# A change to a kernel

A Trainium2 kernel in raw Bass. Each change is traced through the code before it is run; then its result is given, and at the end why.

## The inputs

From the reference program:

~~~python
kernel_name = 'mk_macaron_d1_jaxref_r8_7b8864'
_drawn_inputs = setup_inputs
def setup_inputs(seed: int=0):
    np.random.seed(seed)
    _w = jnp.asarray
    def _L0_attn_setup():
        import jax, jax.numpy as jnp
        import numpy as np
        B, S, E, H, G = (2, 256, 256, 16, 4)
        D = E // H
        key = jax.random.key(seed)
        ks = jax.random.split(key, 7)
        scale = 1.0 / np.sqrt(E)
        x = jax.random.normal(ks[0], (B, S, E), dtype=jnp.float32)
        Wq = jax.random.normal(ks[1], (H, E, D), dtype=jnp.float32) * scale
        bq = jax.random.normal(ks[2], (H, D), dtype=jnp.float32) * 0.02
        Wk = jax.random.normal(ks[3], (G, E, D), dtype=jnp.float32) * scale
        bk = jax.random.normal(ks[4], (G, D), dtype=jnp.float32) * 0.02
        Wv = jax.random.normal(ks[5], (G, E, D), dtype=jnp.float32) * scale
        bv = jax.random.normal(ks[6], (G, D), dtype=jnp.float32) * 0.02
        return {'x': x, 'Wq': Wq, 'bq': bq, 'Wk': Wk, 'bk': bk, 'Wv': Wv, 'bv': bv}
    _L0_attn_in = _L0_attn_setup()
    def _L0_ffn_setup():
        import jax, jax.numpy as jnp
        import numpy as np
        H, I, E = (256, 512, 8)
        B, S = (2, 256)
        key = jax.random.key(seed)
        ks = jax.random.split(key, 5)
        scale = 0.02
        return {'hidden_states': jax.random.normal(ks[0], (B, S, H), dtype=jnp.float32), 'router_w': jax.random.normal(ks[1], (H, E), dtype=jnp.float32) * scale, 'gate_w': jax.random.normal(ks[2], (E, H, I), dtype=jnp.float32) * scale, 'up_w': jax.random.normal(ks[3], (E, H, I), dtype=jnp.float32) * scale, 'down_w': jax.random.normal(ks[4], (E, I, H), dtype=jnp.float32) * scale}
    _L0_ffn_in = _L0_ffn_setup()
    _d = {'L0_attn_x': _L0_attn_in['x'], 'L0_attn_Wq': _L0_attn_in['Wq'], 'L0_attn_bq': _L0_attn_in['bq'], 'L0_attn_Wk': _L0_attn_in['Wk'], 'L0_attn_bk': _L0_attn_in['bk'], 'L0_attn_Wv': _L0_attn_in['Wv'], 'L0_attn_bv': _L0_attn_in['bv'], 'L0_ffn_router_w': _L0_ffn_in['router_w'], 'L0_ffn_gate_w': _L0_ffn_in['gate_w'], 'L0_ffn_up_w': _L0_ffn_in['up_w'], 'L0_ffn_down_w': _L0_ffn_in['down_w']}
    _x0 = _d['L0_attn_x']
    _d['L0_attn_x'] = jax.random.normal(jax.random.fold_in(jax.random.key(seed), 1), (8, 256, 256), dtype=_x0.dtype)
    del _x0
    return _d
def setup_inputs(seed=0):
    import zlib
    import numpy as np
    out = dict(_drawn_inputs(seed))
    spreads = {}
    factors = {'L0_attn_bq': 8.0,
     'L0_attn_bk': 8.0,
     'L0_ffn_router_w': 4.376,
     'L0_ffn_gate_w': 4.08,
     'L0_ffn_up_w': 4.045,
     'L0_ffn_down_w': 4.043}
    for name, (base, spread) in spreads.items():
        noise = np.random.default_rng([zlib.crc32(name.encode()), seed]).standard_normal(out[name].shape)
        drawn = base * np.exp(spread * noise) if base else spread * noise
        out[name] = jnp.asarray(drawn.astype(out[name].dtype))
    for name, factor in factors.items():
        out[name] = (out[name] * factor).astype(out[name].dtype)
    return out
~~~

## The kernel

This version passes the check below. Parts that the changes do not touch are left out, as marked.

~~~python
from contextlib import ExitStack
import concourse.bass as bass
import numpy as np
from concourse import mybir
F32 = mybir.dt.float32
BF16 = mybir.dt.bfloat16
I32 = mybir.dt.int32
ALU = mybir.AluOpType
ACT = mybir.ActivationFunctionType
AX = mybir.AxisListType
P = 128
B, S, H = 8, 256, 256
T = B * S
NT = T // P
C = H // P
TB = S // P
NE, I = 8, 512
# ... lines 18 to 23 left out
NP = 2 * NE + 1
# ... lines 25 to 28 left out
NH, NG, D = 16, 4, 16
HG = NH // NG
# ... lines 31 to 34 left out
Q_PART = (0, 0, 0, 2, 1, 1)
K_PART = (2, 1, 0, 0, 0, 1)
KROWS = len(Q_PART) * D
EARLY = 3
WARM = 10
# ... lines 40 to 45 stand in the diff
NV = 11
XG, OB, QB, VB = NE, 4, 3, 4
FIRST_B = (5, 6)
FIRST = 5
STAGE = 8
SLOTS = 4
# ... lines 52 to 54 left out
FINAL = B - 1
NQV = 4
QW = 64
NQB = S // QW
LATE = NH // 4 * B - 7
# ... lines 60 to 62 left out
CONSTB = {"identb": P, "before": P, "ones": P, "iota": P, "toks": NT * 2, "mask": HG * P}
CONSTB_AT = dict(zip(CONSTB, np.cumsum([0] + list(CONSTB.values())[:-1]).tolist()))
CONSTB_N = sum(CONSTB.values())
# ... lines 66 to 71 stand in the diff
    return p == MIX or p >= NP
def mixed_before(p):
    return (p > MIX) + max(p - NP, 0)
def constants():
# ... lines 76 to 78 left out
    def put(a, at, name, v):
        v = np.asarray(v, np.float32).reshape(-1, np.asarray(v).shape[-1])
        a[:, at[name]:at[name] + v.shape[1]] = v
# ... lines 82 to 100 left out
    half = np.arange(QW)
    put(b, CONSTB_AT, "mask", np.tile(np.where(half[None, :] > half[:, None], NEG, 0.0), (P // QW, HG * P // QW)))
    return f, b
def macaron(nc, x, wq, bq, wkv, bk, bv, router, wall, constf, constb, onerow,
            out):
    with ExitStack() as ctx:
        def sb(name, shape, dt=F32):
            return ctx.enter_context(nc.sbuf_tensor(name, shape, dt))
        def sem(name):
            return ctx.enter_context(nc.semaphore(name))
# ... lines 111 to 122 left out
        bk_s = sb("bk_s", [NG * D, 1])
# ... lines 124 to 169 left out
        half = QB * NH * S // 2
# ... lines 171 to 183 left out
        qp = views["qp"].rearrange("p a b c -> p (a b c)").bitcast(BF16).rearrange(
            "p (r k i m q) -> p r k i m q", r=2, k=3, i=NQB, m=2)
        stage = area[:, half:half + NQ * WE].rearrange("p (q n) -> p q n", q=NQ)
        avg = area[:, 0:P]
        zeros = PTf[:, 4 * I:5 * I]
        def part(at, *shape):
# ... lines 190 to 202 left out
        k32 = sb("k32", [NG * D, S])
# ... lines 204 to 206 left out
        Qs = area[:, 0:half].bitcast(BF16).rearrange("p (r h i n) -> p r h i n", r=QB, h=NH // 2, i=NQB)
        Ks = area[:, half:full].bitcast(BF16).rearrange("p (r h s) -> p r h s", r=QB, h=NG)
        V = sb("V", [P, VB, TB, NG, 2 * D])
        mxa = sb("mxa", [P, 2, NH // 2, NQB])
        nmx = sb("nmx", [P, NH // 2, NQB], BF16)
        mT = sb("mT", [NH // 2 * NQB, P], BF16)
# ... lines 213 to 215 left out
        OT = sb("OT", [P, 2, S])
        wide = xnrT[:].rearrange("p c s -> p (c s)")[:, 0:C * SLOTS * 32].rearrange("p (c q n) -> p c q n", c=C, q=SLOTS)
# ... lines 218 to 220 left out
        at = sb("at", [P, TB, HG * D])
        bank = [ctx.enter_context(nc.psum_tensor(f"bank{i}", [P, 512], F32)) for i in range(8)]
# ... lines 223 to 225 left out
        def cstb(name):
            return cb[:, CONSTB_AT[name]:CONSTB_AT[name] + CONSTB[name]]
        ident, identb = cst("ident"), cstb("identb")
        rsf = rs[:].bitcast(F32)
        s_x = [sem(f"s_x{b}") for b in range(B)]
        s_cf = sem("s_cf")
        s_wr = sem("s_wr")
        s_cb = sem("s_cb")
# ... lines 234 to 240 stand in the diff
        s_const = sem("s_const")
        s_one = sem("s_one")
        dve = sem("dve")
        pool = sem("pool")
        s_st = [sem(f"s_st{k}") for k in range(3)]
# ... lines 246 to 251 left out
        s_ls = sem("s_ls")
# ... lines 253 to 281 left out
        a_kv = sem("a_kv")
        a_q32 = sem("a_q32")
        a_k32 = sem("a_k32")
        a_v = sem("a_v")
        a_vt = sem("a_vt")
        a_vp = sem("a_vp")
        a_qh = sem("a_qh")
# ... lines 289 to 294 stand in the diff
        a_nm = sem("a_nm")
        a_mp = sem("a_mp")
        a_ms = sem("a_ms")
        a_mq = [sem(f"a_mq{i}") for i in range(QB)]
        a_st = sem("a_st")
        a_e = sem("a_e")
# ... lines 301 to 304 left out
        a_x3 = sem("a_x3")
# ... lines 306 to 321 left out
        def ln_stats(k, i, seen):
# ... lines 323 to 331 left out
            nc.vector.tensor_scalar(rs[:, t0:t1], hv[:, t0:t1], -1.0, RSQRT_MAGIC,
                                    ALU.mult, ALU.add).then_inc(s_st[k], 1)
# ... lines 334 to 373 left out
        def ln_newton(k, i, seen, eng=nc.gpsimd):
            t0, t1 = tiles(k, i)
            v, r, n = ve[:, t0:t1], rsf[:, t0:t1], nw[:, t0:t1]
            eng.wait_ge(s_st[k], i + 1)
# ... lines 378 to 398 left out
        def round_stats_done(b, seen):
            nc.vector.wait_ge(a_x3, NG * B if b == FINAL else NG * b)
# ... lines 401 to 413 left out
        def round_guess(b, seen):
            nc.vector.wait_ge(dve, seen[0])
            nc.vector.tensor_scalar(of_round(rs[:], b), of_round(hv[:], b), -1.0, RSQRT_MAGIC,
                                    ALU.mult, ALU.add).then_inc(s_st[2], 1)
# ... lines 418 to 420 left out
        def round_newton(b, seen, *part):
            eng, steps = (nc.vector, newton_dve) if b == FINAL else (nc.gpsimd, newton)
            eng.wait_ge(s_st[2], b + 1)
# ... lines 424 to 430 left out
        def ln_apply(b, eng=nc.vector, which=range(TB)):
            done, n = (s_rs[1], 1 + (b >= 1) + (b >= 2)) if b < 5 else (s_rs[2], b - 4)
            eng.wait_ge(done, n)
            if b >= 2:
                eng.wait_ge(s_xp[1], b - 1)
                eng.wait_ge(s_xn, TB * b)
            for i in which:
                t = TB * b + i
                eng.tensor_scalar(xn[:, b % 2, i, :], xt[:, t, :], mv[:, t, 0:1], rsf[:, t:t + 1],
                                  ALU.subtract, ALU.mult).then_inc(s_xn, 1)
        def ln_transpose(k, b, ps):
            if k == 0:
                nc.tensor.wait_ge(s_x[b], 16)
            elif k == 1:
                nc.tensor.wait_ge(s_xn, TB * (b + 1))
            else:
                nc.tensor.wait_ge(a_x3, NG * (b + 1))
            src = xn[:, b % 2] if k == 1 else xt[:, TB * b:TB * b + TB]
            o = ps[:].rearrange("p (c s) -> p c s", c=C)
            for i in range(TB):
                for c in range(C):
                    last = nc.tensor.transpose(o[:, c, i * P:(i + 1) * P],
                                               src[:, i, c * P:(c + 1) * P], ident)
            last.then_inc(s_xp[k], 1)
        def ln_evacuate(k, b, ps):
            nc.scalar.wait_ge(s_xp[k], b + 1)
            dst = xnT[:, b % 2] if k < 2 else xnrT[:]
            nc.scalar.copy(dst, ps[:].rearrange("p (c s) -> p c s", c=C)).then_inc(s_xs[k], 1)
# ... lines 459 to 465 stand in the diff
        def centre_dve():
            v = nc.vector
            v.wait_ge(s_wc, 1)
# ... lines 469 to 472 left out
            v.tensor_copy(wide[:, :, 0, 0:NE], wrc[:]).then_inc(s_wc, 1)
        def spread_router(p):
            p.wait_ge(s_wc, 3)
            for q in range(1, SLOTS):
                p.tensor_copy(wide[:, :, q, NE * q:NE * q + NE], wrc[:]).then_inc(s_wc, 1)
        def round_of(b):
            return next(i for i, (b0, b1) in enumerate(LOGIT_ROUNDS) if b0 <= b < b1)
        def logits_first(b):
# ... lines 481 to 486 left out
            elif i == 0:
# ... lines 488 to 510 left out
        def logits(b, ps):
            pe = nc.tensor
            pe.wait_ge(s_xs[2], b + 1)
            for i in range(TB):
                for c in range(C):
                    last = pe.matmul(ps[:, i * NE:(i + 1) * NE], xnrT[:, c, i * P:(i + 1) * P],
                                     wrc[:, c, :], start=(c == 0), stop=(c == C - 1))
            last.then_inc(s_lp[1], 1)
        def logits_copy(b, ps):
            a = nc.scalar
            a.wait_ge(s_lp[1], b + 1)
            a.copy(lg[:, TB * b:TB * b + TB], ps[:, 0:TB * NE].rearrange("p (t e) -> p t e", e=NE)).then_inc(s_ls, 1)
        def route_scale(l, phase):
# ... lines 524 to 529 left out
            else:
                v.wait_ge(s_ls, t1 // TB)
# ... lines 532 to 540 left out
        def rows_written(eng, phase):
            if phase == 0:
                eng.wait_ge(s_rowa, 16 * BA)
            else:
                eng.wait_ge(s_rowb, 16 * (B - BA))
        def write_rows(eng, b):
            eng.wait_ge(a_x3, NG * (b + 1))
# ... lines 548 to 696 left out
        def warm(n=WARM, ps=bank[3]):
            for i in range(n):
                nc.tensor.matmul(ps[:], identb, cstb("mask"), start=True, stop=True)
        def first_ranks_pe(l, ranks, counts):
            pe = nc.tensor
            pe.wait_ge(s_oh[l], 1)
            first_counts_pe(counts)
            n = TA * NE
            o2 = oh[:].rearrange("p t e -> p (t e)")[:, 0:n]
            pe.matmul(ranks[:, 0:n], cstb("before"), o2, start=True, stop=False)
            for s in range(1, TA):
                last = pe.matmul(ranks[:, s * NE:n], cstb("ones"), o2[:, 0:n - s * NE],
                                 start=False, stop=(s == TA - 1))
            last.then_inc(s_ra[l], 1)
# ... lines 711 to 714 left out
        def first_slots_pe(l, ps):
            pe = nc.tensor
            for t in range(TA):
                if t == 0:
                    pe.wait_ge(s_ja[l], 2)
                if t == TA // 2:
                    pe.wait_ge(s_ja[l], 3)
                last = pe.matmul(ps[:, 0:NV * NE], R1[:, t, :], V1[:, t].rearrange("p k e -> p (k e)"),
                                 start=(t == 0), stop=(t == TA - 1))
            last.then_inc(s_sa[l], 1)
# ... lines 725 to 745 left out
        def tiles_over(eng, l):
            eng.wait_ge(s_us[l], 3)
# ... lines 748 to 895 left out
        def ffn_down(l, n, off):
# ... lines 897 to 904 left out
            for i in range(IC):
                at = 2 * C * I + i * H
                if n == MIX:
                    for q in range(NQ):
                        last = pe.matmul(y[SUB * q:SUB * q + SUB, :], hT[:, n % 2, i, SUB * q:SUB * q + SUB],
                                         stage[:, q, at:at + H], start=(i == 0), stop=(i == IC - 1),
                                         tile_position=(0, SUB * q))
                else:
                    last = pe.matmul(y, hT[:, n % 2, i, :],
                                     W[:, bass.ds(off + at, H)] if mixed(n) else W[:, off + at:off + at + H],
                                     start=(i == 0), stop=(i == IC - 1))
            last.then_inc(f_y[l], 1)
        def further_pe(l, j, used, off):
            pe = nc.tensor
            if j == 2 * NE + NO:
                closing_pe(l, j, off)
# ... lines 921 to 926 stand in the diff
                if mixed(j - 1):
                    ffn_transpose_hidden(l, j - 1)
# ... lines 929 to 949 stand in the diff
            for j in range(NP):
                if j == 0:
                    ffn_transpose(l, 0)
                    if l == 0:
                        warm(2, bank[2])
                    else:
                        ln_transpose(2, B - 1, bank[4])
# ... lines 957 to 964 left out
                if j + 1 < NP:
# ... lines 966 to 968 left out
                if l == 1 and j == 0:
                    logits(B - 1, bank[7])
# ... lines 971 to 977 left out
        def ffn_act(l):
            a = nc.scalar
            def copy_tile(n):
# ... lines 981 to 983 left out
                a.copy(xT[:, n % 2], bank[5][:, 0:H].rearrange("p (c s) -> p c s", c=C)).then_inc(f_xs[l], 1)
# ... lines 985 to 1103 left out
        def a_proj_q(b, ps=(bank[7], bank[7]), halves=(0, 1)):
            pe = nc.tensor
            if 0 in halves:
                pe.wait_ge(s_xs[1], b + 1)
            for m in halves:
                for c in range(C):
                    last = pe.matmul(ps[m][:, m * S:(m + 1) * S], wq_s[:, c, m * P:(m + 1) * P],
                                     xnT[:, b % 2, c, :], start=(c == 0), stop=(c == C - 1))
                last.then_inc(a_q, 1)
        def a_proj_kv(b, ps=bank[6]):
            for c in range(C):
                last = nc.tensor.matmul(ps[:, 0:S], wkv_s[:, c, :], xnT[:, b % 2, c, :],
                                        start=(c == 0), stop=(c == C - 1))
            last.then_inc(a_kv, 1)
        def a_vt_act(b, ps=bank[6]):
            a = nc.scalar
            a.wait_ge(a_kv, b + 1)
            if b >= 1:
                a.wait_ge(a_vp, b)
            a.copy(vT[NG * D:P], ps[NG * D:P, 0:S]).then_inc(a_vt, 1)
        def a_vt_pe(b, ps=bank[6]):
            nc.tensor.wait_ge(a_vt, b + 1)
            nc.tensor.wait_ge(a_k32, b + 1)
            for i in range(TB):
                last = nc.tensor.transpose(ps[:, S + i * NG * D:S + (i + 1) * NG * D],
                                           vT[NG * D:P, i * P:(i + 1) * P], ident[NG * D:P, NG * D:P])
            last.then_inc(a_vp, 1)
        def a_split_act(b, ps=(bank[7], bank[7])):
            a = nc.scalar
            if b >= 1:
                a.wait_ge(a_qr, 2 * b)
# ... lines 1135 to 1138 left out
            last.then_inc(a_q32, 1)
# ... lines 1140 to 1142 left out
        def a_high_q(b):
            a = nc.scalar
            if b >= 2:
                a.wait_ge(a_qs[(b - 2) % QB], stacks_written(b - 2))
            a.wait_ge(a_q32, b + 1)
            a.copy(qp[:, b % 2, 0], q32[:]).then_inc(a_qh, 1)
        def a_high_k(b):
            a = nc.scalar
            a.wait_ge(a_k32, b + 1)
            a.copy(kp[:, b % 2, 0], k32[:]).then_inc(a_qh, 1)
        def a_split_act3(b):
            a = nc.scalar
            a.wait_ge(a_qr, 2 * b + 1)
            a.copy(qp[:, b % 2, 1], qr[:]).then_inc(a_qm, 1)
            a.wait_ge(a_qr, 2 * b + 2)
            a.copy(kp[:, b % 2, 1], kr[:]).then_inc(a_qm, 1)
        def a_split_dve(b, ps=bank[6]):
            a_split_k(b, ps)
            a_split_v(b, ps)
        def a_split_k(b, ps=bank[6]):
            v = nc.vector
            v.wait_ge(a_kv, b + 1)
# ... lines 1165 to 1170 stand in the diff
            v.tensor_tensor(V[:, b % VB, :, :, 0:D],
                            ps[:, S:S + TB * NG * D].rearrange("p (t g d) -> p t g d", t=TB, g=NG),
                            bv_s[:].rearrange("p (g d) -> p g d", g=NG).unsqueeze(1).to_broadcast([P, TB, NG, D]),
                            ALU.add).then_inc(a_v, 1)
# ... lines 1175 to 1177 left out
        def a_rest_q(b, v=nc.vector):
            v.wait_ge(a_qh, 2 * b + 1)
            if b >= 1:
                v.wait_ge(a_ql, 2 * b)
            v.tensor_tensor(qr[:], q32[:], qp[:, b % 2, 0], ALU.subtract).then_inc(a_qr, 1)
        def a_rest_k(b, v=nc.vector):
            v.wait_ge(a_qh, 2 * b + 2)
            v.tensor_tensor(kr[:], k32[:], kp[:, b % 2, 0], ALU.subtract).then_inc(a_qr, 1)
        def a_split_dve3(b, v=nc.vector):
            v.wait_ge(a_qm, 2 * b + 1)
            v.tensor_tensor(qp[:, b % 2, 2], qr[:], qp[:, b % 2, 1], ALU.subtract).then_inc(a_ql, 1)
            v.wait_ge(a_qm, 2 * b + 2)
            v.tensor_tensor(kp[:, b % 2, 2], kr[:], kp[:, b % 2, 1], ALU.subtract).then_inc(a_ql, 1)
        def a_stack_q(eng, b, part):
            r = b % QB
            if b >= QB and part == 0:
                eng.wait_ge(a_st, 3 * NG * (b - QB + 1))
            eng.wait_ge((a_qh, a_qm, a_ql)[part], 2 * b + 1)
# ... lines 1196 to 1250 stand in the diff
            if b >= 1:
                v.wait_ge(a_mp, b)
            v.tensor_scalar(nmx[:], mxa[:, b % 2], -1.0, None, ALU.mult).then_inc(a_nm, 1)
        def a_neg_pe(b):
            pe = nc.tensor
            pe.wait_ge(a_nm, b + 1)
            pe.transpose(bankm[0:NH // 2 * NQB, 0:P], nmx[:].rearrange("p h i -> p (h i)"), identb).then_inc(a_mp, 1)
        def a_neg_copy(b):
            v = nc.vector
            v.wait_ge(a_mp, b + 1)
            if b >= 1:
                v.wait_ge(a_mq[(b - 1) % QB], 16 * ((b - 1) // QB + 1))
            v.tensor_copy(mT[:], bankm[0:NH // 2 * NQB, 0:P]).then_inc(a_ms, 1)
        def a_scores(n, u):
            pe = nc.tensor
            b, g = divmod(n, NG)
            r = b % QB
            if g == 0 and u == 0:
                pe.wait_ge(a_mq[r], 16 * (b // QB + 1))
            if n >= 1:
                pe.wait_ge(a_e, 3 * (n - 1) + u + 1)
            i0, k0 = ((0, 0), (2, 0), (2, P))[u]
            for h in range(2):
                o = bank[u][:, h * S:(h + 1) * S].rearrange("p (m i q) -> p i m q", m=2, i=2)
                last = pe.matmul(o, Ks[0:KROWS + 1, r, g, k0:k0 + P],
                                 Qs[0:KROWS + 1, r, 2 * g + h, i0:i0 + 2].rearrange("p i (m q) -> p i m q", m=2),
                                 start=True, stop=True)
            last.then_inc(a_st, 1)
        def a_exp(n, u):
# ... lines 1280 to 1283 left out
            a.activation(PT[:, n % 2, u * 512:(u + 1) * 512], bank[u][:], ACT.Exp,
                         scale=D ** -0.5).then_inc(a_e, 1)
# ... lines 1286 to 1292 left out
        def a_values(n):
            pe = nc.tensor
            b, g = divmod(n, NG)
            pe.wait_ge(a_pm, 2 * n + 2)
            pe.wait_ge(a_v, b + 1)
            if n >= 1:
                pe.wait_ge(a_os, n)
            c0 = (n % 2) * S
            early = PT[:, n % 2, 0:1024].rearrange("p (u h q) -> p h u q", u=2, h=HG)
            for h in range(HG):
                pe.matmul(bank[5][32 * h:32 * h + 32, c0:c0 + S].rearrange("p (u q) -> p u q", u=2),
                          V[:, b % VB, 0, g, :], early[:, h], start=True, stop=False, tile_position=(0, 32 * h))
            for h in range(HG):
                last = pe.matmul(bank[5][32 * h:32 * h + 32, c0 + P:c0 + S], V[:, b % VB, 1, g, :],
                                 PT[:, n % 2, 1024 + h * P:1024 + (h + 1) * P], start=False, stop=True,
                                 tile_position=(0, 32 * h))
            last.then_inc(a_o, 1)
        def a_values_copy(n):
# ... lines 1311 to 1314 left out
            a.copy(OT[:, n % 2, :], bank[5][:, (n % 2) * S:(n % 2) * S + S]).then_inc(a_os, 1)
        def heads_bank(n):
            return bank[3] if n >= LATE and n % 2 else bank[7]
        def a_heads_pe(n):
            pe = nc.tensor
            pe.wait_ge(a_os, n + 1)
            if n > LATE:
                pe.wait_ge(a_x3, n - 1)
            elif n == LATE:
                pe.wait_ge(a_am, 3 * NG * B)
            elif n >= 1:
                pe.wait_ge(a_x3, n)
            for i in range(TB):
                last = pe.transpose(heads_bank(n)[:, i * P:(i + 1) * P], OT[:, n % 2, i * P:(i + 1) * P], ident)
            last.then_inc(a_ot, 1)
# ... lines 1330 to 1338 left out
        def a_heads_add(n, seen):
            b, g = divmod(n, NG)
            nc.vector.wait_ge(dve, seen[0])
            xs = xt[:, TB * b:TB * b + TB, HG * D * g:HG * D * (g + 1)]
            nc.vector.tensor_tensor(xs, xs, at[:], ALU.add).then_inc(a_x3, 1)
        def owners(n):
# ... lines 1345 to 1347 left out
            v.tensor_scalar(own[:, n % 2, 0:P], cstb("iota"), tok, None, ALU.is_equal)
            v.tensor_scalar(own[:, n % 2, P:S], cstb("iota"), float(P), tok, ALU.add, ALU.is_equal).then_inc(s_own, 1)
        def rest_pe(n, first):
            pe = nc.tensor
            pe.wait_ge(s_own, n - (NP - 2) + 1)
            pe.wait_ge(f_o[0], n + 1)
            for i in range(TB):
                last = pe.matmul(bank[0][:, i * H:(i + 1) * H], own[:, n % 2, i * P:(i + 1) * P], ob[:, n % OB, :],
# ... lines 1356 to 1358 left out
        def rest_dve(seen):
            v = nc.vector
            v.wait_ge(s_x[0], 32)
# ... lines 1362 to 1367 stand in the diff
        @block.sync
        def _(sp):
            for b in range(B):
                sp.dma_start(xt[:, TB * b:TB * b + TB, :],
                             x[S * b:S * b + S, :].rearrange("(t p) f -> p t f", p=P)).then_inc(s_x[b], 16)
            def load_expert(e):
                n = WE // 3
                for m in range(3):
                    sp.dma_start(W[:, e * WE + m * n:e * WE + (m + 1) * n],
# ... lines 1377 to 1379 left out
            for e in range(EARLY, NE):
                sp.wait_ge(s_pace, e - EARLY + 1)
                load_expert(e)
            for dst, src in ((wq_s[:], wq.rearrange("(c p) e -> p c e", p=P)),
                             (wkv_s[:], wkv.rearrange("(c p) e -> p c e", p=P)),
                             (bq_s[:], bq), (bk_s[:], bk), (bv_s[:], bv)):
                sp.dma_start(dst, src).then_inc(s_aw, 16)
            sp.wait_ge(s_most, 1)
            sp.wait_ge(f_up[0], MIX + 1)
            for b in range(B):
                if b == 1:
                    sp.wait_ge(s_fin[0], 1)
# ... lines 1392 to 1408 stand in the diff
            a_stack_k(sp, 2, 2)
            for b in range(B):
                if b + 1 < B:
                    a_max_row(sp, b + 1)
                if b + 3 < B:
                    a_stack(sp, b + 3)
        @block.gpsimd
        def _(p):
            seen = [0]
            p.memset(wide, 0.0).then_inc(s_const, 1)
            nc.gpsimd.memset(V[:], 0.0).then_inc(s_const, 1)
            p.wait_ge(s_const, 2)
            nc.gpsimd.memset(V[:, :, :, :, D:D + 1], 1.0).then_inc(s_const, 1)
            p.wait_ge(s_const, 3)
            spread_router(p)
            zero_rows(p)
            ffn_pool(0, seen)
            ln_newton(1, 1, seen)
# ... lines 1427 to 1433 stand in the diff
            for n in range(NG * B):
                if n + 1 < NG * B:
                    a_mask(n + 1)
                b, g = divmod(n, NG)
                if g < TB and b + 4 < B:
                    ln_apply(b + 4, p, (g,))
# ... lines 1440 to 1443 left out
                if n == LATE - 2:
                    round_newton(B - 3, seen, (0, 1))
                if n == LATE - 1:
                    round_newton(B - 3, seen, (2,))
                if LATE + 2 <= n < LATE + 5:
                    round_newton(B - 2, seen, (n - LATE - 2,))
            ffn_pool(1, seen)
        @block.scalar
        def _(a):
# ... lines 1453 to 1467 left out
            ln_evacuate(1, 0, PRO_T[0])
            a_split_act(0, PRO_Q[0])
            a_high_q(0)
            a_vt_act(0, PRO_KV[0])
            a_high_k(0)
            a_split_act3(0)
            a_stack_k(a, 0, 0)
            a_stack_k(a, 0, 1)
            ln_evacuate(1, 1, PRO_T[1])
            a_split_act(1, PRO_Q[1])
            a_vt_act(1, PRO_KV[1])
            a_high_q(1)
            a_high_k(1)
            ln_evacuate(1, 2, PRO_T[2])
# ... lines 1482 to 1492 stand in the diff
            for n in range(NG * B):
                b, g = divmod(n, NG)
                more = n + 1 < NG * B
                prep = b + 3 < B
                if more:
# ... lines 1498 to 1502 left out
                if more:
# ... lines 1504 to 1509 left out
                if prep and g == 0:
                    a_split_act(b + 3)
                    a_vt_act(b + 3)
                if g == 3 and b >= 1:
                    logits_copy(b - 1, bank[6])
                if n == LATE:
# ... lines 1516 to 1518 left out
            write_rows(a, B - 1)
            ffn_act(1)
        @block.vector
# ... lines 1522 to 1528 stand in the diff
                    centre_dve()
            ln_stats(0, 0, seen)
            ln_newton(0, 0, seen, v)
# ... lines 1532 to 1554 left out
            ln_apply(0)
# ... lines 1556 to 1561 left out
            a_split_k(0, PRO_KV[0])
# ... lines 1563 to 1565 left out
            ln_apply(1)
            for t in range(t1 - TB, t1):
                ln_sums(1, t, seen)
            ln_stats(1, 2, seen)
# ... lines 1570 to 1600 stand in the diff
                    round_stats_done(b, seen)
                if g == 1 and prep:
# ... lines 1603 to 1610 stand in the diff
                    a_split_dve2(b + 3)
                if g == 1 and b + 1 < B:
# ... lines 1613 to 1620 stand in the diff
                    a_neg_dve(b + 1)
                if g == 0 and b + 5 < B:
                    round_stats_next(b, seen)
                if g == 2 and b < B - 2:
                    round_guess(b, seen)
                if n == LATE:
                    route_scale(1, 0)
                    round_stats(B - 2, seen)
                if n == LATE + 1:
                    route_choice(1, 0, seen, (0, 1))
                if n == LATE + 2:
                    route_choice(1, 0, seen, (2,))
                    first_values(1, seen)
                if n == LATE + 3:
                    first_ranks(1, seen, bank[4])
                if n == LATE + 5:
# ... lines 1637 to 1643 left out
        def _(pe):
            pe.wait_ge(s_zero, 1)
# ... lines 1646 to 1648 left out
            for b in range(B):
                if b >= 2:
                    pe.wait_ge(s_xs[0], b - 1)
                ln_transpose(0, b, bank[6 + b % 2])
                if b == 0:
                    centre_pe()
                elif b == BA + 1:
# ... lines 1656 to 1661 left out
                if b == BA + 1:
                    pe.wait_ge(s_cb, 16)
                    first_ranks_pe(0, bank[5], bank[1])
                if b == B - 1:
                    first_slots_pe(0, bank[1])
            logits_first(B - 1)
            warm(WARM_WAIT // 2, bank[2])
# ... lines 1669 to 1761 stand in the diff
    a = {k: np.asarray(v) for k, v in inputs.items()}
    cf, cbf = constants()
    import ml_dtypes
    wq = a["L0_attn_Wq"].reshape(NH // 2, 2, H, D).transpose(2, 1, 3, 0).reshape(H, -1)
    bq = a["L0_attn_bq"].reshape(NH // 2, 2, D).transpose(1, 2, 0).reshape(2, P)
    arrays = {
        "x": a["L0_attn_x"].reshape(T, H),
        "wq": np.ascontiguousarray(wq),
        "bq": np.ascontiguousarray(bq.T),
        "wkv": np.concatenate([a["L0_attn_Wk"].transpose(1, 2, 0).reshape(H, -1),
                               a["L0_attn_Wv"].transpose(1, 0, 2).reshape(H, -1)], 1),
        "bk": np.ascontiguousarray(a["L0_attn_bk"].T).reshape(NG * D, 1),
        "bv": np.ascontiguousarray(np.broadcast_to(a["L0_attn_bv"].reshape(1, -1), (P, NG * D))),
# ... lines 1775 to 1778 left out
        "onerow": np.ones((1, QB * NG * S), ml_dtypes.bfloat16),
# ... lines 1780 to 1783 left out
    out = nc.dram_tensor("out", (T, H), F32, kind="ExternalOutput").ap()
# ... lines 1785 to 1787 left out
~~~

## The check

Each version is built for the chip and then run in the instruction-level simulator with its race detector on. The run must end, and the outputs must be finite and agree with the reference within bounds. A version can fail by a data race, a semaphore race, a deadlock, NaN or inf, wrong values, a read of memory that it has not written, or a refusal by the build. The simulator fills memory that was never written with NaN and refuses most reads of bytes that still belong to an earlier tile. The race detector takes semaphore waits and drains, with what follows from them, as order. Queue order serves between TensorE's matmuls and transposes, except in the row-tile case below; on another engine it does not order a compute instruction's write after an earlier compute instruction's read, whatever the distance. It also counts as data races, when nothing orders them, two engines on one PSUM bank and 32-partition quadrant, reads included; two matmuls from different row tiles of one tiling mode into one bank and quadrant; and two Pool instructions in which different Q7 cores both read or both write the same 16 partitions, the cores being counted from each operand's start partition. A wait on an engine's compute instruction covers its earlier compute instructions. Most reads of SBUF or PSUM bytes last written under another tensor's name are refused, padding included.

## Change 1, to the kernel above

~~~diff
--- before.py
+++ after.py
@@ -40,6 +40,9 @@
 WARM_ARM = 8
 WARM_REST = 6
 DOUBLE = 5
+FIRST_HALF = 2 * NG
+AHEAD = NG + 3
+SCORES = 3 * NG + 3
 WARM_FRONT = 7
 WARM_WAIT = 12
 PHASE_TILES = ((0, TA), (TA, NT))
@@ -66,6 +69,15 @@
 def split_partitions(a, n):
     (row, p), *cols = a.ap
     return bass.AP(a.tensor, a.offset, [[row * (p // n), n], [row, p // n], [1, int(np.prod([c for _, c in cols]))]])
+def chunk(n):
+    if n < FIRST_HALF:
+        return divmod(n, 2)
+    if n < 3 * NG:
+        return n - FIRST_HALF, 2
+    return divmod(n, 3)
+def chunks(n, u):
+    at = 3 * (n + AHEAD) + u
+    return range(at, at + 1) if at < 3 * NG * B else ()
 def tile_of(p):
     return p if p < MIX or p >= NP else 2 * NE if p == MIX else p - 1
 def mixed(p):
@@ -234,7 +246,6 @@
         s_zero = sem("s_zero")
         s_lt = sem("s_lt")
         s_lc = sem("s_lc")
-        s_avg = sem("s_avg")
         s_wc = sem("s_wc")
         s_aw = sem("s_aw")
         s_w = [sem(f"s_w{e}") for e in range(NE)]
@@ -289,6 +300,7 @@
         a_qr = sem("a_qr")
         a_qm = sem("a_qm")
         a_ql = sem("a_ql")
+        a_qa = sem("a_qa")
         a_qs = [sem(f"a_qs{i}") for i in range(QB)]
         a_a = sem("a_a")
         a_am = sem("a_am")
@@ -459,7 +471,7 @@
         def centre_pe():
             pe = nc.tensor
             pe.wait_ge(s_wr, 16)
-            pe.wait_ge(s_avg, 1)
+            pe.wait_ge(s_zero, 2)
             for c in range(C):
                 last = pe.matmul(bank[5][:, 0:NE], avg, wr[:, c, :], start=(c == 0), stop=(c == C - 1))
             last.then_inc(s_wc, 1)
@@ -921,6 +933,8 @@
                 return
             with pe.If(used <= j - NP):
                 closing_pe(l, j, off)
+                if l == 0 and j == NP:
+                    attention_pe()
             with pe.Else():
                 at_j = weights_at(j - NP)
                 ffn_transpose(l, j)
@@ -929,21 +943,15 @@
                 ffn_gate_up(l, j, at_j)
                 ffn_down(l, j - 1, off)
                 further_pe(l, j + 1, used, at_j)
+                if l == 0 and j == NP:
+                    attention_pe()
         def closing_pe(l, j, off):
-            pe = nc.tensor
             if mixed(j - 1):
                 ffn_transpose_hidden(l, j - 1)
             ffn_down(l, j - 1, off)
             if l == 0:
                 rest_pe(j - 2, True)
                 rest_pe(j - 1, False)
-                warm(WARM_ARM)
-                pe.wait_ge(s_st[1], 1)
-                warm(WARM_REST)
-                pe.wait_ge(s_aw, 16 * 5)
-                ln_transpose(1, 0, PRO_T[0])
-                a_proj_q(0, PRO_Q[0])
-                a_proj_kv(0, PRO_KV[0])
         def ffn_pe(l):
             pe = nc.tensor
             offs = [(tile_of(j) % NE) * WE for j in range(NP)]
@@ -1165,6 +1173,11 @@
             if b >= 1:
                 v.wait_ge(a_qr, 2 * b)
             v.tensor_scalar(k32[:], ps[0:NG * D, 0:S], bk_s[:], None, ALU.add).then_inc(a_k32, 1)
+        def a_keys_act(b, ps):
+            a = nc.scalar
+            a.wait_ge(a_kv, b + 1)
+            a.wait_ge(a_qr, 2 * b)
+            a.activation(k32[:], ps[0:NG * D, 0:S], ACT.Identity, bias=bk_s[:]).then_inc(a_k32, 1)
         def a_split_v(b, ps=bank[6]):
             v = nc.vector
             v.wait_ge(a_vp, b + 1)
@@ -1196,55 +1209,63 @@
             third = qp[:, b % 2, part].rearrange("p i m q -> p (i m q)")
             for k in [k for k, q in enumerate(Q_PART) if q == part]:
                 eng.dma_start(Qs[k * D:k * D + D, r].rearrange("d h i n -> d (h i n)"), third).then_inc(a_qs[r], 16)
+        def a_first_q(eng, part, half):
+            i0 = NQB // 2 * (1 - half)
+            eng.wait_ge((a_qh, a_qm, a_ql)[part], 1)
+            third = qp[:, 0, part, i0:i0 + NQB // 2].rearrange("p i m q -> p (i m q)")
+            for k in [k for k, q in enumerate(Q_PART) if q == part]:
+                eng.dma_start(Qs[k * D:k * D + D, 0, :, i0:i0 + NQB // 2].rearrange("d h i n -> d h (i n)"),
+                              third).then_inc((a_qa, a_qs[0])[half], 16)
         def a_stack_k(eng, b, part):
             r = b % QB
             eng.wait_ge((a_qh, a_qm, a_ql)[part], 2 * b + 2)
             third = kp[:, b % 2, part]
             for k in [k for k, q in enumerate(K_PART) if q == part]:
-                eng.dma_start(Ks[k * D:k * D + D, r].rearrange("d g s -> d (g s)"), third).then_inc(a_qs[r], 16)
+                eng.dma_start(Ks[k * D:k * D + D, r].rearrange("d g s -> d (g s)"), third).then_inc(
+                    a_qs[r] if b else a_qa, 16)
         def a_stack(sp, b):
             for part in range(3):
                 a_stack_q(sp, b, part)
                 a_stack_k(sp, b, part)
         def stacks_written(b):
-            return 16 * (len(Q_PART) + len(K_PART)) * (b // QB + 1)
+            n = 16 * (len(Q_PART) + len(K_PART))
+            return n * (b // QB) + (16 * len(Q_PART) if b % QB == 0 else n)
         def a_max_row(sp, b):
             r = b % QB
             sp.wait_ge(a_ms, b + 1)
             sp.dma_start(Qs[KROWS:KROWS + 1, r].rearrange("o h i n -> o (h i n)"), mT[:]).then_inc(a_mq[r], 16)
-        def a_max_pe(m, u):
-            pe = nc.tensor
+        def a_max_pe(n):
+            pe = nc.tensor
+            m, u = chunk(n)
             b, g = divmod(m, NG)
             r = b % QB
-            if g == 0 and u == 0:
+            if n == 0:
+                pe.wait_ge(a_qa, 16 * (len(Q_PART) + len(K_PART)))
+            elif n == FIRST_HALF or b > 0 and g == 0 and u == 0:
                 pe.wait_ge(a_qs[r], stacks_written(b))
-            n = 3 * m + u
             if n >= 2:
                 pe.wait_ge(a_am, n - 1)
             o = bank[3 + n % 2]
-            blocks = ((3, 0, 2 * P),), ((2, 0, 2 * P), (0, 3 * QW, 2 * P)), ((1, 0, P),)
             for h in range(2):
-                for i, at, step in blocks[u]:
+                for i, at in (((3, 0),), ((2, 0),), ((1, 0), (0, 2 * QW)))[u]:
                     w = QW * (i + 1)
-                    pe.matmul(o[:, h * step + at:h * step + at + w], Qs[0:KROWS, r, 2 * g + h, i, :],
+                    pe.matmul(o[:, 2 * P * h + at:2 * P * h + at + w], Qs[0:KROWS, r, 2 * g + h, i, :],
                               Ks[0:KROWS, r, g, 0:w], start=(h == 0 and at == 0), stop=False)
-            diagonal = (slice(3 * QW, 4 * QW), slice(2 * QW, 4 * QW), slice(QW, 2 * QW))[u]
-            wide = (2 * P, 2 * P, P)[u]
-            n = diagonal.stop - diagonal.start
-            pe.matmul(o[:, 0:2 * wide].rearrange("p (h k) -> p h k", h=2)[:, :, diagonal], identb,
-                      cstb("mask")[:, 0:2 * n].rearrange("p (h k) -> p h k", h=2),
+            diagonal = (slice(3 * QW, 4 * QW), slice(2 * QW, 3 * QW), slice(QW, 3 * QW))[u]
+            w = diagonal.stop - diagonal.start
+            pe.matmul(o[:].rearrange("p (h k) -> p h k", h=2)[:, :, diagonal], identb,
+                      cstb("mask")[:, 0:2 * w].rearrange("p (h k) -> p h k", h=2),
                       start=False, stop=True).then_inc(a_a, 1)
-        def a_max_dve(m, u):
-            v = nc.vector
+        def a_max_dve(n):
+            v = nc.vector
+            m, u = chunk(n)
             b, g = divmod(m, NG)
-            n = 3 * m + u
             v.wait_ge(a_a, n + 1)
-            o = bank[3 + n % 2][:, 0:(2 * S, 2 * S, S)[u]].rearrange("p (h k) -> p h k", h=2)
+            o = bank[3 + n % 2][:].rearrange("p (h k) -> p h k", h=2)
             out = mxa[:, b % 2, 2 * g:2 * g + 2]
-            if u == 1:
-                v.tensor_reduce(out[:, :, 0], o[:, :, 3 * QW:4 * QW], AX.X, ALU.max)
-                o = o[:, :, 0:3 * QW]
-            v.tensor_reduce(out[:, :, (3, 2, 1)[u]], o, AX.X, ALU.max).then_inc(a_am, 1)
+            if u == 2:
+                v.tensor_reduce(out[:, :, 0], o[:, :, 2 * QW:3 * QW], AX.X, ALU.max)
+            v.tensor_reduce(out[:, :, 3 - u], o[:, :, 0:(4 - u) * QW], AX.X, ALU.max).then_inc(a_am, 1)
         def a_neg_dve(b):
             v = nc.vector
             v.wait_ge(a_am, 3 * NG * (b + 1))
@@ -1362,6 +1383,105 @@
             v.wait_ge(s_rest, 1)
             first = xt[:, 0:TB, :]
             link(v.tensor_tensor(first, first, bank[0][:].rearrange("p (t f) -> p t f", t=TB), ALU.add), seen)
+        def attention_pe():
+            pe = nc.tensor
+            warm(WARM_ARM)
+            pe.wait_ge(s_st[1], 1)
+            warm(WARM_REST)
+            pe.wait_ge(s_aw, 16 * 5)
+            ln_transpose(1, 0, PRO_T[0])
+            a_proj_q(0, PRO_Q[0])
+            a_proj_kv(0, PRO_KV[0])
+            warm(WARM_REST)
+            pe.wait_ge(a_qr, 2)
+            warm(WARM_REST)
+            ln_transpose(1, 1, PRO_T[1])
+            a_vt_pe(0, PRO_KV[0])
+            warm(2)
+            a_proj_q(1, PRO_Q[1])
+            a_proj_kv(1, PRO_KV[1])
+            pe.wait_ge(s_one, 16)
+            for n in range(3 * AHEAD):
+                a_max_pe(n)
+                if n == 0:
+                    a_vt_pe(1, PRO_KV[1])
+                if n == 3:
+                    ln_transpose(1, 2, PRO_T[2])
+                if n == 5:
+                    pe.wait_ge(a_q32, 1)
+                    a_proj_q(2, PRO_Q[2], (0,))
+                if n == 7:
+                    a_proj_q(2, PRO_Q[2], (1,))
+                if n == 9:
+                    pe.wait_ge(a_v, 1)
+                    pe.wait_ge(a_k32, 1)
+                    a_proj_kv(2, PRO_KV[2])
+                if n >= 3 * NG - 2:
+                    warm(2, bank[0])
+                if n == 3 * NG - 1:
+                    a_neg_pe(0)
+                    a_vt_pe(2, PRO_KV[2])
+                if n == 3 * NG + 1:
+                    pe.wait_ge(a_q32, 3)
+                    ln_transpose(1, 3, PRO_T[3])
+                if n == SCORES:
+                    warm(3, bank[0])
+                    pe.wait_ge(a_v, 3)
+                    for i in range(3):
+                        a_scores(0, i)
+            for n in range(NG * B):
+                b, g = divmod(n, NG)
+                if n + 1 < NG * B:
+                    a_scores(n + 1, 0)
+                for c in chunks(n, 0):
+                    a_max_pe(c)
+                if n + 1 < NG * B:
+                    a_scores(n + 1, 1)
+                if g == 1 and b + 3 < B:
+                    a_vt_pe(b + 3)
+                if g == 2 and b >= 1:
+                    pe.wait_ge(a_ms, min(b + 2, B))
+                    if b >= 2:
+                        pe.wait_ge(s_ls, b - 1)
+                    ln_transpose(2, b - 1, bank[6])
+                if g == 3 and b >= 1:
+                    logits(b - 1, bank[6])
+                for c in chunks(n, 1):
+                    a_max_pe(c)
+                if n + 1 < NG * B:
+                    a_scores(n + 1, 2)
+                if g == 1:
+                    if b >= 2:
+                        pe.wait_ge(s_ls, b - 1)
+                    pe.wait_ge(a_v, min(b + 4, B))
+                    if b + 1 < B:
+                        a_neg_pe(b + 1)
+                a_values(n)
+                for c in chunks(n, 2):
+                    a_max_pe(c)
+                if g == 0 and b + 3 < B:
+                    if n >= 2:
+                        pe.wait_ge(a_x3, n - 1)
+                    a_proj_q(b + 3)
+                    a_proj_kv(b + 3)
+                if g == 0 and b == B - 3:
+                    pe.wait_ge(s_ls, b - 1)
+                    warm(5, bank[6])
+                if n == LATE + 2:
+                    first_ranks_pe(1, bank[4], bank[4][:, P:])
+                if n == LATE + 4:
+                    first_slots_pe(1, bank[4][:, P:])
+                if n >= 1:
+                    pe.wait_ge(a_q32, min(b + 4, B))
+                    a_heads_pe(n - 1)
+                if g == 3 and b + 4 < B:
+                    pe.wait_ge(a_ms, b + 2)
+                    if b >= 1:
+                        pe.wait_ge(s_ls, b)
+                    ln_transpose(1, b + 4, bank[6])
+            a_heads_pe(NG * B - 1)
+            pe.wait_ge(s_ls, B - 1)
+            ffn_pe(1)
         PRO_T = (bank[6], bank[0], bank[6], bank[7])
         PRO_Q = ((bank[7], bank[4]), (bank[1], bank[1]), (bank[7], bank[7]))
         PRO_KV = (bank[5], bank[2], bank[5])
@@ -1392,17 +1512,21 @@
                 sp.dma_start(xt[:, TB * b:TB * b + TB, :],
                              x2d[S * b:S * b + S, :].rearrange("(t p) f -> p t f", p=P)).then_inc(s_x[b], 16)
             sp.dma_start(Ks[KROWS:KROWS + 1].rearrange("o r g s -> o (r g s)"), onerow).then_inc(s_one, 16)
-            a_stack_q(sp, 0, 0)
-            a_stack_q(sp, 0, 1)
-            a_stack_q(sp, 0, 2)
+            a_first_q(sp, 0, 0)
+            a_first_q(sp, 1, 0)
+            a_first_q(sp, 2, 0)
             a_stack_k(sp, 0, 2)
+            a_first_q(sp, 0, 1)
+            a_first_q(sp, 1, 1)
+            a_first_q(sp, 2, 1)
             a_stack_q(sp, 1, 0)
             a_stack_q(sp, 1, 1)
             a_stack_k(sp, 1, 1)
             a_stack_q(sp, 1, 2)
             a_stack_k(sp, 1, 2)
+            a_max_row(sp, 0)
             a_stack_q(sp, 2, 0)
-            a_max_row(sp, 0)
+            a_stack_k(sp, 2, 0)
             a_stack_q(sp, 2, 1)
             a_stack_k(sp, 2, 1)
             a_stack_q(sp, 2, 2)
@@ -1427,7 +1551,6 @@
             ln_newton(1, 2, seen)
             a_split_dve2(1, p)
             a_split_dve3(1, p)
-            ln_apply(3, p)
             a_split_dve2(2, p)
             a_split_dve3(2, p)
             a_mask(0)
@@ -1482,11 +1605,11 @@
             a_split_act3(1)
             a_stack_k(a, 1, 0)
             a_split_act(2, PRO_Q[2])
-            a_vt_act(2, PRO_KV[2])
+            a_keys_act(2, PRO_KV[2])
             a_high_q(2)
             a_high_k(2)
+            a_vt_act(2, PRO_KV[2])
             a_split_act3(2)
-            a_stack_k(a, 2, 0)
             ln_evacuate(1, 3, PRO_T[3])
             for u in range(3):
                 a_exp(0, u)
@@ -1522,7 +1645,7 @@
         def _(v):
             seen = [0]
             v.memset(R1[:, 0:4, :], 0.0).then_inc(s_zero, 1)
-            v.memset(avg, 1.0 / H).then_inc(s_avg, 1)
+            v.memset(avg, 1.0 / H).then_inc(s_zero, 1)
             for t in range(*tiles(0, 0)):
                 ln_sums(0, t, seen)
                 if t == 1:
@@ -1570,31 +1693,25 @@
             v.wait_ge(s_const, 3)
             a_split_v(0, PRO_KV[0])
             a_split_k(1, PRO_KV[1])
-            for m in range(NG + 3):
-                for u in range(3):
-                    a_max_dve(m, u)
-                    if (m, u) == (0, 0):
-                        ln_apply(2)
-                    if (m, u) == (0, 2):
-                        a_split_v(1, PRO_KV[1])
-                    if (m, u) == (2, 1):
-                        a_split_k(2, PRO_KV[2])
-                    if (m, u) == (3, 0):
-                        a_split_v(2, PRO_KV[2])
-                    if (m, u) == (NG - 1, 2):
-                        a_neg_dve(0)
-                        a_neg_copy(0)
+            for n in range(3 * AHEAD):
+                a_max_dve(n)
+                if n == 2:
+                    ln_apply(2)
+                if n == 3 * NG - 1:
+                    a_neg_dve(0)
+                    a_neg_copy(0)
+                    a_split_v(1, PRO_KV[1])
+                    ln_apply(3)
+                    a_split_v(2, PRO_KV[2])
             for n in range(NG * B):
                 b, g = divmod(n, NG)
-                m = n + NG + 3
-                more = m < NG * B
                 prep = b + 3 < B
                 if g == 1 and prep:
                     a_split_k(b + 3)
                 if n >= 2:
                     a_heads_sum(n - 2, seen)
-                if more:
-                    a_max_dve(m, 0)
+                for c in chunks(n, 0):
+                    a_max_dve(c)
                 if n >= 2:
                     a_heads_div(n - 2, seen)
                 if g == 2 and 1 <= b < B - 2:
@@ -1603,8 +1720,8 @@
                     a_split_v(b + 3)
                 if n >= 2:
                     a_heads_add(n - 2, seen)
-                if more:
-                    a_max_dve(m, 1)
+                for c in chunks(n, 1):
+                    a_max_dve(c)
                 if g == 2 and b < B - 2:
                     round_aggr(b, seen)
                 if g == 1 and prep:
@@ -1613,8 +1730,8 @@
                     a_neg_copy(b + 1)
                 if g == 2 and b < B - 2:
                     round_eps(b, seen)
-                if more:
-                    a_max_dve(m, 2)
+                for c in chunks(n, 2):
+                    a_max_dve(c)
                 if g == 2 and b < B - 2:
                     round_half(b, seen)
                 if g == 0 and b + 1 < B:
@@ -1669,93 +1786,6 @@
             logits_pick(2)
             warm(WARM_WAIT // 2, bank[2])
             ffn_pe(0)
-            ln_transpose(1, 1, PRO_T[1])
-            a_vt_pe(0, PRO_KV[0])
-            a_proj_q(1, PRO_Q[1])
-            a_proj_kv(1, PRO_KV[1])
-            pe.wait_ge(s_one, 16)
-            for m in range(NG + 3):
-                for u in range(3):
-                    a_max_pe(m, u)
-                    if (m, u) == (0, 1):
-                        a_vt_pe(1, PRO_KV[1])
-                    if (m, u) == (0, 2):
-                        ln_transpose(1, 2, PRO_T[2])
-                    if (m, u) == (1, 1):
-                        pe.wait_ge(a_q32, 1)
-                        a_proj_q(2, PRO_Q[2], (0,))
-                    if (m, u) == (1, 2):
-                        a_proj_q(2, PRO_Q[2], (1,))
-                    if (m, u) == (2, 0):
-                        pe.wait_ge(a_v, 1)
-                        pe.wait_ge(a_k32, 1)
-                        a_proj_kv(2, PRO_KV[2])
-                    if (m, u) == (2, 2):
-                        a_vt_pe(2, PRO_KV[2])
-                    if m == NG - 1 or m == NG or (m, u) == (NG + 1, 0):
-                        warm(1, bank[0])
-                    if (m, u) == (NG - 1, 2):
-                        a_neg_pe(0)
-                    if (m, u) == (NG, 1):
-                        pe.wait_ge(a_q32, 3)
-                        ln_transpose(1, 3, PRO_T[3])
-                    if (m, u) == (NG + 1, 0):
-                        for i in range(3):
-                            a_scores(0, i)
-            for n in range(NG * B):
-                b, g = divmod(n, NG)
-                m = n + NG + 3
-                if n + 1 < NG * B:
-                    a_scores(n + 1, 0)
-                if m < NG * B:
-                    a_max_pe(m, 0)
-                if n + 1 < NG * B:
-                    a_scores(n + 1, 1)
-                if g == 1 and b + 3 < B:
-                    a_vt_pe(b + 3)
-                if g == 2 and b >= 1:
-                    pe.wait_ge(a_ms, min(b + 2, B))
-                    if b >= 2:
-                        pe.wait_ge(s_ls, b - 1)
-                    ln_transpose(2, b - 1, bank[6])
-                if g == 3 and b >= 1:
-                    logits(b - 1, bank[6])
-                if m < NG * B:
-                    a_max_pe(m, 1)
-                if n + 1 < NG * B:
-                    a_scores(n + 1, 2)
-                if g == 1:
-                    if b >= 2:
-                        pe.wait_ge(s_ls, b - 1)
-                    pe.wait_ge(a_v, min(b + 4, B))
-                    if b + 1 < B:
-                        a_neg_pe(b + 1)
-                a_values(n)
-                if m < NG * B:
-                    a_max_pe(m, 2)
-                if g == 0 and b + 3 < B:
-                    if n >= 2:
-                        pe.wait_ge(a_x3, n - 1)
-                    a_proj_q(b + 3)
-                    a_proj_kv(b + 3)
-                if g == 0 and b == B - 3:
-                    pe.wait_ge(s_ls, b - 1)
-                    warm(5, bank[6])
-                if n == LATE + 2:
-                    first_ranks_pe(1, bank[4], bank[4][:, P:])
-                if n == LATE + 4:
-                    first_slots_pe(1, bank[4][:, P:])
-                if n >= 1:
-                    pe.wait_ge(a_q32, min(b + 4, B))
-                    a_heads_pe(n - 1)
-                if g == 3 and b + 4 < B:
-                    pe.wait_ge(a_ms, b + 2)
-                    if b >= 1:
-                        pe.wait_ge(s_ls, b)
-                    ln_transpose(1, b + 4, bank[6])
-            a_heads_pe(NG * B - 1)
-            pe.wait_ge(s_ls, B - 1)
-            ffn_pe(1)
 def kernel(**inputs):
     import concourse.bacc as bacc
     from concourse.bass_utils import run_bass_kernel_spmd
~~~

### Trace

1. Hunks in order.
 - Constants `FIRST_HALF`=8, `AHEAD`=7, `SCORES`=15; helpers `chunk` and `chunks`.
 - `s_avg` dropped, `a_qa` added; `centre_pe` waits `s_zero` 2.
 - `further_pe` calls `attention_pe` in both branches at j == NP; `closing_pe` loses its warm and projection tail.
 - New `a_keys_act`: ACT, PSUM to `k32`.
 - New `a_first_q`; `a_stack_k` uses `a_qa` for batch 0; `stacks_written` is recounted.
 - `a_max_pe` and `a_max_dve` take a flat n, with new blocks in banks 3 and 4.
 - `attention_pe` holds the former PE tail with reordered prologue steps.
 - SP order: `a_max_row(sp, 0)` earlier, `a_stack_k(sp, 2, 0)` moved from ACT. Pool loses `ln_apply(3, p)`.
 - ACT swaps the order of `a_vt_act(2)` and splits keys itself. The avg memset bumps `s_zero`. The DVE prologue is reordered.

2. Chunk numbering. n=0..7 gives (0,0),(0,1)...(3,1); n=8..11 gives (0,2)..(3,2); n=12 gives (4,0). The prologue runs 0..20; main trip n=0 starts at 21 = (7,0); trip n=24 ends at 95. Every (m,u) appears once, in the same order on PE and DVE. `a_a >= n+1` and `a_am >= n-1` keep the two banks alternating.

3. Does the new tiling cover the scores? u=0: block i=3, columns 0:256, mask at 192:256. u=1: i=2, 0:192, mask 128:192. u=2: i=1 at 0:128 and i=0 at 128:192, mask 64:192, which is the 64-wide diagonal of i=1 followed by that of i=0; the mask repeats every 64 columns. The second half of the bank starts at 256. Only the first matmul has start. The Trainium skill's PSUM page states that such a matmul clears bits over the whole bank, and that a later one without it overwrites where the bit is clear. So i=0 and h=1 overwrite and the mask adds. The reductions read 0:256, 0:192, 0:128 and 128:192, all written, into slots 3, 2, 1, 0.

4. Are the halves of Q there when read? `a_first_q(…, 0)` has i0 = 2, so blocks 2,3 count on `a_qa`: six DMAs, 96. Batch-0 keys add six: parts 0 and 1 from ACT (3+2), part 2 from SP (1). The total 192 is what n=0 awaits. Chunks 0..7 read only i=3,2. At n=8 PE waits `a_qs[0] >= stacks_written(0)` = 96, the six half-1 DMAs. With QB = 3, b=3 gives 192+96 = 288 and b=6 gives 480, matching 96 plus full sets. Destination 16×8×256 and source 128×256 hold the same elements in the same (d,h) order.

5. `a_high_q(2)` overwrites `qp[:, 0]` after only `a_qs[0] >= 96`. Could half-0 or key DMAs counted on `a_qa` still be reading? `a_q32 >= 3` comes from `a_split_act(2)`, which needs the results of `a_proj_q(2)`, issued at n=5 and n=7, behind PE's wait for all 192. Its `a_q` wait is among left-out lines, but it consumes bank 7 from that product. `kp[:, 0]` follows from `a_k32 >= 3`, whose `a_keys_act` waits `a_kv >= 3` (n=9). Later Pool and ACT parts inherit this through `a_qr` and `a_qm`.

6. `a_keys_act(2)`: ACT reads bank 5 partitions 0:64 with a [64,1] bias, legal operands. `k32` readers for batch 1 are `a_high_k(1)` and `a_rest_k(1)`; `a_qr >= 4` covers the second, which waited on the first. `a_k32` now rises from DVE, DVE, ACT, DVE. The ACT increment follows value 2 through `a_high_k(1)`, and `a_split_k(3)` needs `a_qr >= 6`, which needs `a_high_k(2)` and thus value 3. No two increments float.

7. Is `s_zero` ambiguous? Both printed increments are DVE memsets in sequence; wait 1 means R1, wait 2 means avg. ScalarE/VectorE queues are strict FIFO by the Trainium skill's PSUM page, and the detector lets a wait cover earlier instructions of the engine.

8. Cycle search in the prologue.
 - PE waits `a_qr >= 2` before transposing batch 1. That needs `a_high_q(0)` and `a_high_k(0)`, fed by batch 0's projections, already issued. The DVE rest calls sit in left-out lines before `a_split_v(0)`; `a_split_v(0)` starts at the next hunk.
 - n=3 needs `ln_apply(2)`: DVE runs it after `a_max_dve(2)`, supplied by chunk 2. It closes.
 - n=11: `a_neg_pe(0)` needs `a_nm`, after `a_max_dve(11)`. PE then runs `a_vt_pe(2)`, waiting on `a_vt >= 3`; ACT reaches it after `a_high_q(2)`, whose half-1 DMAs were already required at n=8.
 - DVE then does `a_split_v(1)` (`a_vp` 2, from n=0), `ln_apply(3)` (`s_xp[1] >= 2`, `s_xn >= 6`), and `a_split_v(2)` (`a_vp` 3). PE passes n=12 and 13 with `a_am` 11 and 12, transposes batch 3, and at n=14 needs `a_am` 13, after `a_split_v(2)`, which PE has fed.
 - n=15: scores need `a_mq[0] >= 16`. SP issues `a_max_row(0)` after the batch-1 stacks; those need Pool's `a_split_dve3(1)` and ACT's `a_split_act3(1)`, which need only n=3.
 - Batch 2 stacks come after the max row; first need is n=24, in the main loop. No ring is seen.

9. Banks after the reordering. `a_neg_pe(0)` now precedes `a_vt_pe(2)`. Its bank is left out, but the main-loop waits around `bank[6]` point there; bank 6's last reader, `ln_evacuate(1,2)`, was awaited as `s_xs[1] >= 3` at n=5. Bank 2 before `a_scores(0,2)`: DVE's `a_split_v(1)` is covered by `a_v >= 3`. Bank 1: `a_q32 >= 3` at n=13. Bank 5: `a_proj_kv(2)` waits `a_v` 1 and `a_k32` 1, `a_vt_pe(0)` covered `a_vt` 1; `a_vt_pe(2)` waits `a_vt` 3 and `a_k32` 3. Bank 4: `a_split_act(0)` precedes `a_qh` and so the 192. Bank 0: evacuation awaited by `a_proj_q(1)`.

10. `ln_apply(3)` on DVE: `s_xn` reaches 8 after 6, and Pool's `ln_apply(4)` waits 8. `xn[:, 1]` was released by `s_xp[1] >= 2`. `mxa[:, 0]` is rewritten at chunk 24, whose `a_a` comes after PE's `a_nm` wait, so the same-engine write after read is ordered.

11. Control flow. `attention_pe` appears once in the If at j=NP and once after the recursion in its Else; deeper levels have j>NP. Exactly one copy executes, including `ffn_pe(1)` nested inside. The names `PRO_T`, `PRO_Q`, `PRO_KV` are bound before the block calls it. The register handling of `ffn_pe` is left out, so nesting the second FFN in a branch remains a builder risk without a printed defect.

12. Weighing: the riskiest new access is `a_high_q(2)` over `qp[:, 0]` while `a_qa` DMAs read it, closed by `pe.wait_ge(a_qa, 16 * (len(Q_PART) + len(K_PART)))` ahead of `a_proj_q(2)`. The remaining doubt is branch nesting and left-out waits. The version is expected to run and agree.

Verdict before the run: it passes the check (chance of passing: 77 in 100).

### Result

The version failed with a data race.

~~~text
PsumBankConflict: PSUM bank conflict (core 0): Activation READ(bank0) and the earlier PE WRITE(bank0) both use PSUM bank 0, partitions 0-31, and nothing orders them: the earlier instruction is PE instruction #702 and engine Activation is only synchronized with PE instructions through #686.
Prior Instruction I-5961 :  PE Matmult out=[dt.float32@bank0_set:[[512, 128], [1, 512]]] in=[dt.bfloat16@cb_set+544:[[1056, 128], [1, 512]], dt.bfloat16@cb_set:[[1056, 128], [1, 128]]] start_tensor_calc=True stop_tensor_calc=True tile_size=(128, 128) tile_position=(0, 0) 
Current Instruction I-2044 : ACT Activation wait:S[a_st]>=1 out=[dt.float32@area_set+16384:[[19456, 128], [1, 512]]] in=[dt.float32@bank0_set:[[512, 128], [1, 512]], 0, 0.25, 0] func=ActivationFunctionType.Exp  update:S[a_e]++1
~~~

## Trying a fix

The message sets ACT's first `a_exp` read of bank0, which waits only for `a_st` >= 1, against PE instruction #702, a `warm` matmul of `cstb("mask")` by `identb` into bank0. ACT is ordered behind PE only through #686, which must be the end of `a_scores(0, 0)`. In `attention_pe` the change's `if n >= 3 * NG - 2:` holds for n = 10 to 20, yet batch 0's first scores are issued at n = SCORES = 15. So `warm(2, bank[0])` at n = 16 to 20 overwrites unread scores. The old condition stopped at (NG + 1, 0), chunk 15, ahead of the scores. A repair must end bank-0 warming there. A later wait for `a_e` would still leave the scores overwritten. The `warm(3, bank[0])` at n = 15 precedes the scores and is harmless.

~~~diff
--- before.py
+++ after.py
@@ -1417,5 +1417,5 @@
                     pe.wait_ge(a_k32, 1)
                     a_proj_kv(2, PRO_KV[2])
-                if n >= 3 * NG - 2:
+                if 3 * NG - 2 <= n <= SCORES:
                     warm(2, bank[0])
                 if n == 3 * NG - 1:
~~~

Warming now runs for n = 10 to 15, always before `a_scores(0, 0)` in the same pass, so the matmuls that `a_st` counts are the last writes to bank 0 before `a_exp` reads it. No semaphore count changes, because `warm` increments none. The risk is a fault that the first one hid: the main loop, the batch-3 stack counts on `a_qs[0]`, or the second FFN inside the branch. The traced waits there hold, which favours a pass. Chance of passing: 80 in 100.

The patched version passed the check.

The pass confirms that the race came from the warm-ups at n = 16 to 20. The patch cures it and gives up those five trips' warm-ups; the rest of the change stays. Not run on a chip. One statement is too strong. "A repair must end bank-0 warming there" is false: another free bank would also do. A wait for `a_e` >= 1 before those warm-ups would also do, since the scores would then be overwritten only after their read.

## Why change 1 failed

The deciding rule is the checker's: two engines on one PSUM bank and quadrant need an order. `warm` has no wait of its own, and the first PE wait on `a_e` is in `a_scores(1, 0)`, after the prologue loop. Before the change, the upper end of the removed condition protected these lines.

A chip could be harmed (not run). The Trainium skill's PSUM page reports an error and wrong read data for such a collision, and an Exp that read late would get mask values.

The trace in hindsight. Step 9 went wrong. For bank 0 it wrote only "evacuation awaited by `a_proj_q(1)`", which covers the earlier transposed input. It did not list the later writers.

Step 8 ran the prologue through n = 15 and the scores, but no step visited `warm(2, bank[0])` or trips 16 to 20, though step 2 had counted the prologue as 0 to 20. The diff shows an upper bound being removed, and `warm` is printed whole, so nothing left out was needed to see it.

Step 12 therefore ranked the wrong access as riskiest. Its `qp` argument is not contradicted by the result; the patched version keeps those lines and passes.

To carry over. When a loop's condition for filler matmuls is rewritten, run it to the last trip and check whether the PSUM bank it writes has by then received live results that another engine still has to read.
